# A change to a kernel

A Trainium2 kernel in raw Bass for eight cores. Each change is traced through the code before it is run; then its result is given, and at the end why.

## The inputs

The reference program's inputs, by name, type and shape, before any split over the cores:

~~~text
L0_attn_hidden_states: float32 [8, 4096, 1024]
L0_attn_q_w: float32 [1024, 1024]
L0_attn_k_w: float32 [256, 1024]
L0_attn_v_w: float32 [256, 1024]
L0_attn_o_w: float32 [1024, 1024]
L0_attn_dw_r: float32 [1024, 1, 7]
L0_attn_pw_r: float32 [1024, 1024]
L0_attn_dw_i: float32 [1024, 1, 7]
L0_attn_pw_i: float32 [1024, 1024]
L0_attn_gate_w: float32 [1024, 1024]
L0_attn_alpha_raw: float32 [1]
L0_ffn_w_fc: float32 [4096, 1024]
L0_ffn_b_fc: float32 [4096]
L0_ffn_w_proj: float32 [1024, 4096]
L0_ffn_b_proj: float32 [1024]
~~~

## The kernel

This version passes the check below. Parts that the changes do not touch are left out, as marked.

~~~python
import numpy as np
import ml_dtypes
import concourse.bass as bass
import concourse.mybir as mybir
from concourse.bass_utils import run_bass_kernel_spmd
from concourse.alu_op_type import AluOpType
from contextlib import ExitStack
F32 = mybir.dt.float32
BF16 = mybir.dt.bfloat16
I32 = mybir.dt.int32
I16 = mybir.dt.int16
AF = mybir.ActivationFunctionType
AX = mybir.AxisListType
N_TOK = 4096
D = 1024
C = 64
KS = 7
HID = 4096
NSUB = 32
NT = 16
TT = 256
NG = 4
LR = 29
LI = 28
NL = (LR, LI)
EXPMASK = 0x7F800000
RS_K = float(257 << 23)
TINY = 1e-37
# ... lines 29 to 68 left out
NW_ATT = 10
SEQ = (list(range(10)) + [10, 16, 17, 18, 19, 20] + [11, 21, 22, 23, 24, 25]
       + [12, 26, 27, 28, 29, 30] + [13, 31, 14, 15])
NSEQ = 32
POS0 = [10, 16, 22, 28]
POS_FC = [SEQ.index(16 + m) for m in range(16)]
def build_program():
    nc = bass.Bass("TRN2", target_bir_lowering=False,
                   dynamic_dma_scratch_size=16384)
    def din(name, shape, dtype):
        return nc.dram_tensor(name, list(shape), dtype, kind="ExternalInput").ap()
# ... lines 80 to 87 left out
    dw_h = din("dw", (128, 112), F32)
    alpha_h = din("alpha128", (128, 1), F32)
    bfcP_h = din("bfcP", (128, 32), F32)
    bpj_h = din("bpj128", (128, D), F32)
    wfcP_h = din("wfcP", (16 * 128, 2048), F32)
    wpjP_h = din("wpjP", (16 * 128, 2048), F32)
    Fp_h = din("Fp", (128, 128), BF16)
    Wr_h = din("Wr", (116, 256), BF16)
    Wi_h = din("Wi", (116, 256), BF16)
    Wl_h = din("Wl", (128, 512), BF16)
    I128b_h = din("I128b", (128, 128), BF16)
    NegI_h = din("NegI", (128, 128), BF16)
    mask_h = din("maskc", (128, 128), BF16)
    Sel_h = din("Sel", (128, 64 * LR), BF16)
    out_h = nc.dram_tensor("out", [N_TOK, D], F32, kind="ExternalOutput").ap()
    s_s = nc.dram_tensor("s_s", [N_TOK, D], F32, kind="Internal").ap()
    wfc_s = nc.dram_tensor("wfc_s", [16, 128, 2048], BF16, kind="Internal").ap()
    wpj_s = nc.dram_tensor("wpj_s", [16, 128, 2048], BF16, kind="Internal").ap()
    es = ExitStack()
    def sem(name):
        return es.enter_context(nc.semaphore("s_" + name))
    cst_ld = sem("cst_ld")
    v_cst = sem("v_cst")
    x_ld = [sem("x_ld%d" % k) for k in range(4)]
    v_var = sem("v_var")
    p_rstd = sem("p_rstd")
    v_st = sem("v_st")
    s_xnb = sem("s_xnb")
    t_dft = sem("t_dft")
    s_ev = sem("s_ev")
    qw_ld = sem("qw_ld")
    kv_ld = sem("kv_ld")
    gw_ld = sem("gw_ld")
    ow_ld = sem("ow_ld")
    pw_ld = sem("pw_ld")
    v_gm = sem("v_gm")
    v_one = sem("v_one")
    p_dw = sem("p_dw")
    t_q = sem("t_q")
    s_q = sem("s_q")
    t_k = sem("t_k")
    v_k = sem("v_k")
    t_v = sem("t_v")
    v_v = sem("v_v")
    t_gate = sem("t_gate")
    s_gate = sem("s_gate")
    v_ghl = sem("v_ghl")
    v_xl2 = sem("v_xl2")
    t_sc = sem("t_sc")
    v_max = sem("v_max")
    s_exp = sem("s_exp")
    t_tr = sem("t_tr")
    s_pt = sem("s_pt")
    t_pv = sem("t_pv")
    v_ob = sem("v_ob")
    t_ot = sem("t_ot")
    s_ot = sem("s_ot")
    t_op = sem("t_op")
    s_lo = sem("s_lo")
    v_hz = sem("v_hz")
    t_conv = sem("t_conv")
    s_conv = sem("s_conv")
    t_gbc = sem("t_gbc")
    s_gbc = sem("s_gbc")
    t_pw = sem("t_pw")
    v_h = sem("v_h")
    t_y = sem("t_y")
    s_s2 = sem("s_s2")
    ss_st = [sem("ss_st0"), sem("ss_st1")]
    wst_ld = [sem("wst_ld0"), sem("wst_ld1")]
    wq_st = [sem("wq_st0"), sem("wq_st1")]
    wf_ld = [sem("wf_ld%d" % k) for k in range(4)]
    wp_ld = sem("wp_ld")
    v_wfree = sem("v_wfree")
    v_wq = sem("v_wq")
    t_wtr = sem("t_wtr")
    s_wev = sem("s_wev")
    xa_ld = sem("xa_ld")
    v_xfree = sem("v_xfree")
    v_xq = sem("v_xq")
    t_xtr = sem("t_xtr")
    s_xev = sem("s_xev")
    t_fc = sem("t_fc")
    s_gelu = sem("s_gelu")
    v_int = sem("v_int")
    v_hq = sem("v_hq")
    t_pjc = sem("t_pjc")
    v_y = sem("v_y")
    s_th = sem("s_th")
    v_u = sem("v_u")
    sx_ld = sem("sx_ld")
    v_out = sem("v_out")
    out_st = sem("out_st")
    def sb(name, shape, dtype, stack):
        return stack.enter_context(nc.sbuf_tensor(name, list(shape), dtype))
    I128b = sb("I128b_sb", (128, 128), BF16, es)
    cst = sb("cst", (128, 4), F32, es)
    mean_t = sb("mean_t", (128, NSUB), F32, es)
    rstd_t = sb("rstd_t", (128, NSUB), F32, es)
    nmr_t = sb("nmr_t", (128, NSUB), F32, es)
    bfc_t = sb("bfc_t", (128, 32), F32, es)
    psA = es.enter_context(nc.psum_tensor("psA", [128, 2048], F32))
    psB = es.enter_context(nc.psum_tensor("psB", [128, 2048], F32))
    es_f = ExitStack()
    WfcT = sb("WfcT", (128, 16 * 2048), BF16, es_f)
    gap = sb("gap", (128, 256), F32, es_f)
    WpjT = sb("WpjT", (128, 16 * 2048), BF16, es_f)
    h_t = sb("h_t", (128, 32 * TT), F32, es_f)
    hq_t = sb("hq_t", (128, 32 * TT), BF16, es_f)
    acc_t = sb("acc_t", (128, 512), F32, es_f)
    scb_t = sb("scb_t", (128, 256), BF16, es_f)
    am32 = sb("am32", (128, 32), F32, es_f)
    sc32 = sb("sc32", (128, 32), F32, es_f)
    rs32 = sb("rs32", (128, 32), I32, es_f)
    xa_t = sb("xa_t", (128, 1024), F32, es_f)
    xi_t = sb("xi_t", (128, 1024), BF16, es_f)
    xqT_t = sb("xqT_t", (128, 8 * TT), BF16, es_f)
    s_t = sb("s_t", (128, 1024), F32, es_f)
    x2_t = sb("x2_t", (128, 1024), F32, es_f)
    th_t = sb("th_t", (128, 1024), F32, es_f)
    bpj_t = sb("bpj_t", (128, 1024), F32, es_f)
    es_f.close()
    esM = ExitStack()
    cp_r = sb("cp_r", (128, 8 * 64 * LR), BF16, esM)
    cp_i = sb("cp_i", (128, 8 * 64 * LI), BF16, esM)
    XlTb = sb("XlTb", (128, 8 * 512), BF16, esM)
    pwr = sb("pwr_sb", (128, 8 * D), BF16, esM)
    pwi = sb("pwi_sb", (128, 8 * D), BF16, esM)
    es_ln = ExitStack()
    xt = sb("xt", (128, 4096), F32, es_ln)
    xnb_t = sb("xnb_t", (128, 2048), BF16, es_ln)
    bns = sb("bns", (128, 24), F32, es_ln)
    mv = sb("mv", (128, 4), F32, es_ln)
    es_ln.close()
    es_c = ExitStack()
    QT = sb("QT", (128, 8 * 512), BF16, es_c)
    KT = sb("KT", (128, 2 * 512), BF16, es_c)
    V1 = sb("V1", (128, 16 * 65), BF16, es_c)
    GmT = sb("GmT", (128, 8 * 128), BF16, es_c)
    es_g = ExitStack()
    g32 = sb("g32", (128, D), F32, es_g)
    gtop = sb("gtop", (128, D), BF16, es_g)
    es_g.close()
    Pex = sb("Pex", (128, 2 * 1536), BF16, es_c)
    PT = sb("PT", (128, 1536), BF16, es_c)
    Ob = sb("Ob", (128, 512), BF16, es_c)
    mx = sb("mx", (128, 16), F32, es_c)
    nb = sb("nb", (128, 16), F32, es_c)
    rc = sb("rc", (128, 8), F32, es_c)
    es_c.close()
    dwdg = sb("dwdg", (128, 112 * 128), BF16, esM)
    Lo = sb("Lo", (128, 4 * D), BF16, esM)
    es_b = ExitStack()
    Hbr = sb("Hbr", (128, 8 * 16 * LR), BF16, es_b)
    Hbi = sb("Hbi", (128, 8 * 16 * LR), BF16, es_b)
    Hg = sb("Hg", (128, 4 * D), BF16, es_b)
    gbc = sb("gbc", (128, D), F32, es_b)
    s_ring = sb("s_ring", (128, 2 * D), F32, es_b)
    es_b.close()
    qw = sb("qw_sb", (128, 8 * D), BF16, esM)
    kvw = sb("kvw_sb", (128, 16 * 256), BF16, esM)
    ow = sb("ow_sb", (128, 8 * D), BF16, esM)
    wst = sb("wst", (128, 2 * 2048), F32, esM)
    wq = sb("wq", (128, 2 * 2048), BF16, esM)
    wam = sb("wam", (128, 64), F32, esM)
    wrs = sb("wrs", (128, 64), I32, esM)
    wsc = sb("wsc", (128, 64), BF16, esM)
    Ghl = sb("Ghl", (128, D), BF16, esM)
    Fp = sb("Fp_sb", (128, 128), BF16, esM)
    Wr = sb("Wr_sb", (128, 256), BF16, esM)
    Wi = sb("Wi_sb", (128, 256), BF16, esM)
    Wl = sb("Wl_sb", (128, 512), BF16, esM)
    NegI = sb("NegI_sb", (128, 128), BF16, esM)
    maskb = sb("maskb", (128, 128), BF16, esM)
    Sel = sb("Sel_sb", (128, 64 * LR), BF16, esM)
    dw_t = sb("dw_t", (128, 112), F32, esM)
    alpha_t = sb("alpha_t", (128, 1), F32, esM)
    alpha_sg = sb("alpha_sg", (128, 1), F32, esM)
    esM.close()
    def OT(col, w):
        return qw.ap()[:, col:col + w]
    XL2 = kvw
    def bankA(k, w=512):
        return psA.ap()[:, 512 * k:512 * k + w]
    def bankB(k, w=512):
        return psB.ap()[:, 512 * k:512 * k + w]
    def half(t, k):
        return t.ap()[:, 1024 * (k % 2):1024 * (k % 2) + 1024]
    def quarter(t, k):
        return t.ap()[:, 1024 * (k % 4):1024 * (k % 4) + 1024]
    def dft_slot(n):
        ps = psA if n % 4 < 2 else psB
        return ps.ap()[:, 1024 * (n % 2):1024 * (n % 2) + 1024]
    def dwdg_ap(comp, j, dblk):
        off = 128 * (dblk + 8 * (j + 7 * comp))
        return dwdg.ap()[:, off:off + 128]
    def wstage(n):
        return wst.ap()[:, 2048 * (n % 2):2048 * (n % 2) + 2048]
    def wqs(n):
        return wq.ap()[:, 2048 * (n % 2):2048 * (n % 2) + 2048]
    def wsrc(u):
        if u >= 16:
            return wfcP_h[128 * (u - 16):128 * (u - 15), :]
        return wpjP_h[128 * u:128 * u + 128, :]
    def wdst(u):
        if u >= 16:
            return wfc_s[u - 16]
        return wpj_s[u]
    def blk3(ap):
        return ap.rearrange("p (nb k) -> p nb k", k=32)
    def bc32(ap):
        return ap.unsqueeze(2).broadcast_to([128, 32, 32])
    def tok3(ap, w):
        return ap.rearrange("p (t k) -> p t k", k=w)
    NCST = 11
    def sync_program(e):
        e.dma_start(out=quarter(xt, 0), in_=x_h[0:128, :]).then_inc(x_ld[0], 16)
        e.dma_start(out=quarter(xt, 1), in_=x_h[128:256, :]).then_inc(x_ld[1], 16)
        e.dma_start(out=Fp.ap(), in_=Fp_h).then_inc(cst_ld, 16)
        e.dma_start(out=quarter(xt, 2), in_=x_h[256:384, :]).then_inc(x_ld[2], 16)
        e.dma_start(out=quarter(xt, 3), in_=x_h[384:512, :]).then_inc(x_ld[3], 16)
        e.dma_start(out=I128b.ap(), in_=I128b_h).then_inc(cst_ld, 16)
        e.dma_start(out=bfc_t.ap(), in_=bfcP_h).then_inc(cst_ld, 16)
        e.dma_start(out=Wr.ap()[0:116, :], in_=Wr_h).then_inc(cst_ld, 16)
        e.dma_start(out=Wi.ap()[0:116, :], in_=Wi_h).then_inc(cst_ld, 16)
        e.dma_start(out=Wl.ap(), in_=Wl_h).then_inc(cst_ld, 16)
        e.dma_start(out=NegI.ap(), in_=NegI_h).then_inc(cst_ld, 16)
        e.dma_start(out=maskb.ap(), in_=mask_h).then_inc(cst_ld, 16)
        e.dma_start(out=Sel.ap(), in_=Sel_h).then_inc(cst_ld, 16)
        e.dma_start(out=dw_t.ap(), in_=dw_h).then_inc(cst_ld, 16)
        e.dma_start(out=alpha_t.ap(), in_=alpha_h).then_inc(cst_ld, 16)
        for n in range(4, NSUB):
            e.wait_ge(s_xnb, n - 3)
            e.dma_start(out=quarter(xt, n), in_=x_h[128 * n:128 * n + 128, :]) \
                .then_inc(x_ld[n % 4], 16)
        load_wu(e, 0)
        load_wu(e, 1)
        for n in range(POS_FC[15]):
            load_wu(e, n + 2)
            store_wu(e, n)
        load_wu(e, POS_FC[15] + 2)
        store_wu(e, POS_FC[15])
        e.wait_ge(t_conv, 64)
        for b in range(4):
            for m in range(4 * b, 4 * b + 4):
                e.wait_ge(wq_st[POS_FC[m] % 2], 16 * (POS_FC[m] // 2 + 1))
            e.dma_start(out=WfcT.ap()[:, 8192 * b:8192 * b + 8192].rearrange(
                "p (u x) -> p u x", u=4), in_=wfc_s[4 * b:4 * b + 4].rearrange(
                "u p x -> p u x")).then_inc(wf_ld[b], 16)
        for n in range(POS_FC[15] + 1, NSEQ):
            store_wu(e, n)
        load_x(e, 0)
        load_x(e, 1)
        e.wait_ge(wq_st[0], 16 * NSEQ // 2)
        e.wait_ge(wq_st[1], 16 * NSEQ // 2)
        e.wait_ge(t_y, NSUB)
        for b in range(4):
            e.dma_start(out=WpjT.ap()[:, 8192 * b:8192 * b + 8192].rearrange(
                "p (u x) -> p u x", u=4), in_=wpj_s[4 * b:4 * b + 4].rearrange(
                "u p x -> p u x")).then_inc(wp_ld, 16)
        e.dma_start(out=bpj_t.ap(), in_=bpj_h).then_inc(cst_ld, 16)
        e.wait_ge(ss_st[0], 16 * NSUB // 2)
        e.wait_ge(ss_st[1], 16 * NSUB // 2)
        load_sx(e, 0)
        load_x(e, 2)
        load_x(e, 3)
        for i in range(NT):
            if i + 2 < NT:
                load_x(e, 2 * i + 4)
            if i >= 1:
                store_out(e, 2 * i - 2)
                load_sx(e, 2 * i - 1)
                store_out(e, 2 * i - 1)
                load_sx(e, 2 * i)
            if i + 2 < NT:
                load_x(e, 2 * i + 5)
        store_out(e, NSUB - 2)
        load_sx(e, NSUB - 1)
        store_out(e, NSUB - 1)
        e.wait_ge(out_st, 16 * NSUB)
    def load_wu(e, n):
        if n >= NSEQ:
            return
        if n >= 2:
            e.wait_ge(v_wfree, n - 1)
        e.dma_start(out=wstage(n), in_=wsrc(SEQ[n])).then_inc(wst_ld[n % 2], 16)
    def store_wu(e, n):
        u = SEQ[n]
        if u >= 16:
            e.wait_ge(s_wev, u - 15)
        else:
            e.wait_ge(v_wq, n + 1)
        e.dma_start(out=wdst(u), in_=wqs(n)).then_inc(wq_st[n % 2], 16)
    def load_x(e, n):
        if n == 0:
            e.wait_ge(v_wfree, NSEQ)
        else:
            e.wait_ge(v_xfree, n)
        e.dma_start(out=xa_t.ap(), in_=x_h[128 * n:128 * n + 128, :]).then_inc(xa_ld, 16)
    def load_sx(e, n):
        if n >= 1:
            e.wait_ge(out_st, 16 * n)
        e.dma_start(out=s_t.ap(), in_=s_s[128 * n:128 * n + 128, :]).then_inc(sx_ld, 16)
        e.dma_start(out=x2_t.ap(), in_=x_h[128 * n:128 * n + 128, :]).then_inc(sx_ld, 16)
    def store_out(e, n):
        e.wait_ge(v_out, n + 1)
        e.dma_start(out=out_h[128 * n:128 * n + 128, :], in_=s_t.ap()).then_inc(out_st, 16)
    def load_w(e, dst, src, w, sm):
        e.dma_start(out=dst.rearrange("p (k o) -> p k o", o=w),
                    in_=src.rearrange("(k p) o -> p k o", p=128)).then_inc(sm, 16)
    def gpsimd_program(e):
        load_w(e, qw.ap(), qwT_h, D, qw_ld)
        load_w(e, kvw.ap()[:, 0:2048], kwT_h, 256, kv_ld)
        load_w(e, kvw.ap()[:, 2048:4096], vwT_h, 256, kv_ld)
        load_w(e, pwi.ap(), gwT_h, D, gw_ld)
        e.wait_ge(v_cst, 1)
        for n in range(NSUB):
            e.wait_ge(v_var, n + 1)
            e.tensor_tensor(rstd_t.ap()[:, n:n + 1], rstd_t.ap()[:, n:n + 1],
                            cst.ap()[:, 1:2], op=AluOpType.pow).then_inc(p_rstd, 1)
        load_w(e, ow.ap(), owT_h, D, ow_ld)
        load_w(e, pwr.ap(), pwrT_h, D, pw_ld)
        e.wait_ge(t_gate, 1)
        load_w(e, pwi.ap(), pwiT_h, D, pw_ld)
        e.wait_ge(cst_ld, 16 * NCST)
        e.wait_ge(t_ot, 8)
        for comp in range(2):
            for dblk in range(8):
                for j in range(KS):
                    c = dblk + 8 * (j + KS * comp)
                    last = e.tensor_scalar(dwdg_ap(comp, j, dblk), I128b.ap(),
                                           dw_t.ap()[:, c:c + 1], None, op0=AluOpType.mult)
                last.then_inc(p_dw, 1)
        for n in range(NSUB):
            e.wait_ge(s_s2, n + 1)
            e.dma_start(out=s_s[128 * n:128 * n + 128, :], in_=half(s_ring, n)) \
                .then_inc(ss_st[n % 2], 16)
        e.wait_ge(ss_st[0], 16 * NSUB // 2)
        e.wait_ge(ss_st[1], 16 * NSUB // 2)
    def pe_dft(e, n):
        e.wait_ge(s_xnb, n + 1)
        if n >= 4:
            e.wait_ge(s_ev, n - 3)
        sl = dft_slot(n)
        for dblk in range(8):
            last = e.matmul(sl[:, 128 * dblk:128 * dblk + 128],
                            half(xnb_t, n)[:, 128 * dblk:128 * dblk + 128],
                            Fp.ap(), start=True, stop=True)
        last.then_inc(t_dft, 1)
    def pe_qkv(e):
        e.wait_ge(s_ev, NSUB)
        e.wait_ge(qw_ld, 16)
        for i in range(8):
            if i >= 4:
                e.wait_ge(s_q, i - 3)
            for k in range(8):
                last = e.matmul(bankA(i % 4), qw.ap()[:, D * k + 128 * i:D * k + 128 * i + 128],
                                XlTb.ap()[:, 512 * k:512 * k + 512],
                                start=(k == 0), stop=(k == 7))
            last.then_inc(t_q, 1)
        e.wait_ge(kv_ld, 32)
        for i in range(2):
            for k in range(8):
                last = e.matmul(bankB(i), kvw.ap()[:, 256 * k + 128 * i:256 * k + 128 * i + 128],
                                XlTb.ap()[:, 512 * k:512 * k + 512],
                                start=(k == 0), stop=(k == 7))
            last.then_inc(t_k, 1)
        for cm in range(4):
            for k in range(8):
                last = e.matmul(bankB(2 + cm // 2)[:, 256 * (cm % 2):256 * (cm % 2) + 256],
                                XlTb.ap()[:, 512 * k + 128 * cm:512 * k + 128 * cm + 128],
                                kvw.ap()[:, 2048 + 256 * k:2048 + 256 * k + 256],
                                start=(k == 0), stop=(k == 7))
            if cm % 2 == 1:
                last.then_inc(t_v, 1)
    def pe_gate(e):
        e.wait_ge(gw_ld, 16)
        e.wait_ge(v_gm, 1)
        e.wait_ge(v_k, 2)
        for hf in range(2):
            for k in range(8):
                last = e.matmul(bankB(hf), GmT.ap()[:, 128 * k:128 * k + 128],
                                pwi.ap()[:, D * k + 512 * hf:D * k + 512 * hf + 512],
                                start=(k == 0), stop=(k == 7))
        last.then_inc(t_gate, 1)
    def pe_scores(e, b):
        comp, tp = b // 4, b % 4
        if b == 0:
            e.wait_ge(s_q, 8)
            e.wait_ge(v_k, 2)
        else:
            e.wait_ge(s_exp, b)
        for hb in range(4):
            i = 2 * tp + hb // 2
            r = slice(64 * (hb % 2), 64 * (hb % 2) + 64)
            bk = bankA(hb)
            qa = 512 * i + 256 * comp
            ka = 512 * (i // 4) + 256 * comp
            e.matmul(bk[:, 0:128], QT.ap()[r, qa:qa + 128], KT.ap()[r, ka:ka + 128],
                     start=True, stop=False)
            e.matmul(bk[:, 0:128], I128b.ap(), maskb.ap(), start=False, stop=True)
            e.matmul(bk[:, 128:384], QT.ap()[r, qa + 128:qa + 256], KT.ap()[r, ka:ka + 256],
                     start=True, stop=False)
            last = e.matmul(bk[:, 256:384], I128b.ap(), maskb.ap(), start=False, stop=True)
        last.then_inc(t_sc, 1)
    def pe_ptr(e, b):
        e.wait_ge(s_exp, b + 1)
        if b == 0:
            e.wait_ge(s_gate, 1)
        else:
            e.wait_ge(s_pt, b)
        for z in range(12):
            last = e.transpose(psB.ap().bitcast(BF16)[:, 128 * z:128 * z + 128],
                               Pex.ap()[:, 1536 * (b % 2) + 128 * z:
                                        1536 * (b % 2) + 128 * z + 128], I128b.ap())
        last.then_inc(t_tr, 1)
    def pe_pv(e, b):
        comp, tp = b // 4, b % 4
        e.wait_ge(s_pt, b + 1)
        if b == 0:
            e.wait_ge(v_v, 2)
            e.wait_ge(v_one, 1)
        else:
            e.wait_ge(s_ot, b)
        for hb in range(4):
            kv = 2 * (tp // 2) + hb % 2
            v0 = 65 * (8 * comp + kv)
            v1 = 65 * (8 * comp + 4 + kv)
            p0 = 384 * hb
            o = slice(65 * hb, 65 * hb + 65)
# ... lines 518 to 524 left out
    def pe_otr(e, b):
        e.wait_ge(v_ob, b + 1)
        for qh in range(2):
            for i2 in range(2):
                c = 2 * (512 * (2 + qh) + 384) + 128 * i2
                last = e.transpose(psB.ap().bitcast(BF16)[:, c:c + 128],
                                   Ob.ap()[:, 256 * qh + 128 * i2:256 * qh + 128 * i2 + 128],
                                   I128b.ap())
        last.then_inc(t_ot, 1)
# ... lines 534 to 552 left out
    def pe_conv(e, g, z):
# ... lines 554 to 563 left out
        L = NL[comp]
# ... lines 565 to 571 left out
    def pe_gbc(e, k):
        if k >= 1:
            e.wait_ge(s_gbc, k)
        if k >= 2:
            e.wait_ge(s_s2, 2 * k - 2)
        for hf in range(2):
            last = e.matmul(bankB(2 + hf)[0:116, :], Sel.ap()[:, 116 * k:116 * k + 116],
                            Ghl.ap()[:, 512 * hf:512 * hf + 512], start=True, stop=True)
        last.then_inc(t_gbc, 1)
# ... lines 581 to 657 left out
    def pe_wtr(e, m):
        n = POS_FC[m]
        e.wait_ge(v_wq, n + 1)
        if m >= 1:
            e.wait_ge(s_wev, m)
        for z in range(16):
            last = e.transpose(psA.ap().bitcast(BF16)[:, 128 * z:128 * z + 128],
                               wqs(n)[:, 128 * z:128 * z + 128], I128b.ap())
        last.then_inc(t_wtr, 1)
    def pe_xtr(e, n):
        e.wait_ge(v_xq, n + 1)
        a = n % 2
        if n == 0:
            e.wait_ge(s_wev, 16)
        if n == 1:
            e.wait_ge(v_h, 31)
        for s in range(8):
            last = e.matmul(psA.ap()[:, 1024 * a + 128 * s:1024 * a + 128 * s + 128],
                            xi_t.ap()[:, 128 * s:128 * s + 128], I128b.ap(),
                            start=True, stop=True)
        last.then_inc(t_xtr, 1)
# ... lines 679 to 728 left out
    def dve_scales32(e):
        e.drain()
        e.tensor_scalar_max(am32.ap(), am32.ap(), TINY)
        e.drain()
        e.tensor_scalar(am32.ap().bitcast(I32), am32.ap().bitcast(I32), EXPMASK, None,
                        op0=AluOpType.bitwise_and)
        e.drain()
        e.tensor_scalar_mul(sc32.ap(), am32.ap(), 0.125)
        e.tensor_scalar(rs32.ap(), am32.ap().bitcast(I32), -1.0, RS_K,
                        op0=AluOpType.mult, op1=AluOpType.add)
        e.drain()
    def dve_w(e, j):
        n, part = j // 3, j % 3
# ... lines 742 to 752 left out
            src, dsti, dst = tok3(st, 64), tok3(wi, 64), tok3(wqs(n), 64)
            rsb = rs.unsqueeze(1).broadcast_to([128, 32, 64])
            scb = wsc.ap().unsqueeze(1).broadcast_to([128, 32, 64])
        if part == 0:
            e.wait_ge(wst_ld[n % 2], 16 * (n // 2 + 1))
            e.tensor_reduce(wam.ap(), red, axis=AX.X, op=AluOpType.max,
                            apply_absolute_value=True)
        elif part == 1:
            e.drain()
            e.tensor_scalar_max(wam.ap(), wam.ap(), TINY)
            e.drain()
            e.tensor_scalar(wam.ap().bitcast(I32), wam.ap().bitcast(I32), EXPMASK, None,
                            op0=AluOpType.bitwise_and)
            e.drain()
            e.tensor_scalar_mul(wsc.ap(), wam.ap(), 0.125)
            e.tensor_scalar(wrs.ap(), wam.ap().bitcast(I32), -1.0, RS_K,
                            op0=AluOpType.mult, op1=AluOpType.add)
            e.drain()
            if n >= 2:
                e.wait_ge(wq_st[n % 2], 16 * (n // 2))
            e.tensor_tensor(dsti, src, rsb, op=AluOpType.mult).then_inc(v_wfree, 1)
        else:
            e.drain()
            e.tensor_tensor(dst, dsti, scb, op=AluOpType.mult).then_inc(v_wq, 1)
    def dve_wu(e, n):
        for part in range(3):
            dve_w(e, 3 * n + part)
    def dve_xq(e, n):
        e.wait_ge(xa_ld, 16 * (n + 1))
        e.tensor_scalar(xa_t.ap(), xa_t.ap(), mean_t.ap()[:, n:n + 1],
                        rstd_t.ap()[:, n:n + 1], op0=AluOpType.subtract,
                        op1=AluOpType.mult)
        e.drain()
        e.tensor_reduce(am32.ap(), blk3(xa_t.ap()), axis=AX.X, op=AluOpType.max,
                        apply_absolute_value=True)
        dve_scales32(e)
        if n >= 1:
            e.wait_ge(t_xtr, n)
        xi = xi_t.ap().bitcast(I16)
        e.tensor_tensor(blk3(xi), blk3(xa_t.ap()), bc32(rs32.ap().bitcast(F32)),
                        op=AluOpType.mult).then_inc(v_xfree, 1)
        e.drain()
        e.tensor_tensor(blk3(xi_t.ap()), blk3(xi), bc32(sc32.ap()),
                        op=AluOpType.mult).then_inc(v_xq, 1)
    def dve_amax(e, i, c):
        a = acc_t.ap()
        e.wait_ge(s_gelu, 16 * i + 4 * c + 4)
        src = h_t.ap()[:, 2048 * c:2048 * c + 2048].rearrange("p (t k) -> p k t", k=TT)
        e.drain()
        e.tensor_reduce(a[:, 0:256] if c == 0 else a[:, 256:512], src, axis=AX.X,
                        op=AluOpType.max, apply_absolute_value=True)
        if c in (1, 2):
            e.drain()
            e.tensor_tensor(a[:, 0:256], a[:, 0:256], a[:, 256:512], op=AluOpType.max)
    def dve_hscales(e):
        a = acc_t.ap()
        e.drain()
        e.scalar_tensor_tensor(a[:, 0:256], a[:, 0:256], TINY, a[:, 256:512],
                               op0=AluOpType.max, op1=AluOpType.max)
        e.drain()
        e.tensor_scalar(a[:, 256:512].bitcast(I32), a[:, 0:256].bitcast(I32), EXPMASK, None,
                        op0=AluOpType.bitwise_and)
        e.drain()
        e.tensor_scalar_mul(scb_t.ap(), a[:, 256:512], 0.125)
        e.tensor_scalar(a[:, 0:256].bitcast(I32), a[:, 256:512].bitcast(I32), -1.0, RS_K,
                        op0=AluOpType.mult, op1=AluOpType.add)
        e.drain()
    def dve_hq(e, i, c):
        sl = slice(2048 * c, 2048 * c + 2048)
        if i >= 1:
            e.wait_ge(t_pjc, 4 * i - 4 + c + 1)
        hi = hq_t.ap()[:, sl].bitcast(I16)
        e.tensor_tensor(tok3(hi, TT), tok3(h_t.ap()[:, sl], TT),
                        acc_t.ap()[:, 0:256].unsqueeze(1).broadcast_to([128, 8, TT]),
                        op=AluOpType.mult).then_inc(v_int, 1)
        e.drain()
        e.tensor_tensor(tok3(hq_t.ap()[:, sl], TT), tok3(hi, TT),
                        scb_t.ap().unsqueeze(1).broadcast_to([128, 8, TT]),
                        op=AluOpType.mult).then_inc(v_hq, 1)
    def psy(n):
        return psB.ap()[:, 1024 * (n % 2):1024 * (n % 2) + 1024]
    def dve_y(e, n):
        e.wait_ge(t_pjc, 4 * (n // 2) + 4)
        e.scalar_tensor_tensor(psy(n), psy(n), 0.5, bpj_t.ap(), op0=AluOpType.mult,
                               op1=AluOpType.add).then_inc(v_y, 1)
    def dve_u(e, n):
        e.wait_ge(s_th, n + 1)
        e.scalar_tensor_tensor(th_t.ap(), th_t.ap(), 1.0, psy(n), op0=AluOpType.add,
                               op1=AluOpType.mult).then_inc(v_u, 1)
        e.drain()
    def dve_t1(e, n):
        e.wait_ge(sx_ld, 32 * (n + 1))
        e.scalar_tensor_tensor(s_t.ap(), x2_t.ap(), rstd_t.ap()[:, n:n + 1], s_t.ap(),
                               op0=AluOpType.mult, op1=AluOpType.add)
    def dve_v(e, n):
        e.scalar_tensor_tensor(s_t.ap(), s_t.ap(), nmr_t.ap()[:, n:n + 1], th_t.ap(),
                               op0=AluOpType.add, op1=AluOpType.mult)
        e.drain()
    def dve_o(e, n):
        e.tensor_tensor(s_t.ap(), s_t.ap(), x2_t.ap(), op=AluOpType.add) \
            .then_inc(v_out, 1)
    def dve_ffn(e):
        dve_xq(e, 2)
        e.wait_ge(cst_ld, 16 * (NCST + 1))
        e.tensor_scalar_mul(bpj_t.ap(), bpj_t.ap(), 0.5)
        for c in range(4):
            dve_amax(e, 0, c)
        dve_hscales(e)
        dve_hq(e, 0, 0)
        dve_xq(e, 3)
        for c in range(1, 4):
            dve_hq(e, 0, c)
        for i in range(NT):
            for q in range(16):
                if i + 1 < NT and q % 4 == 3:
                    dve_amax(e, i + 1, q // 4)
                if i >= 1:
                    n = 2 * i - 2
                    if q == 0:
                        dve_y(e, n)
                        dve_y(e, n + 1)
                    if q == 3:
                        dve_u(e, n)
                        dve_t1(e, n)
                        e.drain()
                    if q == 4:
                        dve_v(e, n)
                    if q == 5:
                        dve_o(e, n)
                    if q == 11:
                        dve_u(e, n + 1)
                        dve_t1(e, n + 1)
                        e.drain()
                    if q == 12:
                        dve_v(e, n + 1)
                    if q == 13:
                        dve_o(e, n + 1)
            if i + 2 < NT:
                dve_xq(e, 2 * i + 4)
            if i + 1 < NT:
                dve_hscales(e)
                dve_hq(e, i + 1, 0)
            if i + 2 < NT:
                dve_xq(e, 2 * i + 5)
            if i + 1 < NT:
                for c in range(1, 4):
                    dve_hq(e, i + 1, c)
        for n in (NSUB - 2, NSUB - 1):
            dve_y(e, n)
        for n in (NSUB - 2, NSUB - 1):
            dve_u(e, n)
            dve_t1(e, n)
            e.drain()
            dve_v(e, n)
            dve_o(e, n)
    def dve_nmr(e, n):
        e.wait_ge(p_rstd, n + 1)
        e.scalar_tensor_tensor(nmr_t.ap()[:, n:n + 1], mean_t.ap()[:, n:n + 1], -1.0,
                               rstd_t.ap()[:, n:n + 1], op0=AluOpType.mult,
                               op1=AluOpType.mult).then_inc(v_st, 1)
    def dve_ln(e, n):
        lo = 12 * (n % 2)
        xs = quarter(xt, n)
        m2 = mv.ap()[:, 2 * (n % 2):2 * (n % 2) + 2]
        e.wait_ge(x_ld[n % 4], 16 * (n // 4 + 1))
        e.bn_stats(bns.ap()[:, lo:lo + 6], xs[:, 0:512])
        e.bn_stats(bns.ap()[:, lo + 6:lo + 12], xs[:, 512:1024])
        e.drain()
        e.bn_aggr(m2, bns.ap()[:, lo:lo + 12])
        e.drain()
        e.tensor_copy(mean_t.ap()[:, n:n + 1], m2[:, 0:1])
        e.tensor_scalar_add(rstd_t.ap()[:, n:n + 1], m2[:, 1:2], 1e-5).then_inc(v_var, 1)
        if n >= 1:
            dve_nmr(e, n - 1)
    def dve_kv_evac(e):
        for i in range(2):
            e.wait_ge(t_k, i + 1)
            e.tensor_copy(KT.ap()[:, 512 * i:512 * i + 512], bankB(i)).then_inc(v_k, 1)
        for i in range(2):
            e.wait_ge(t_v, i + 1)
            dst = V1.ap()[:, 520 * i:520 * i + 520].rearrange(
                "p (h w) -> p h w", w=65)[:, :, 0:64]
            e.tensor_copy(dst, tok3(bankB(2 + i), 64)).then_inc(v_v, 1)
        x4 = XlTb.ap().rearrange("p (k c g r) -> p k c g r", k=8, c=2, r=32)
        y4 = XL2.ap().rearrange("p (k g c r) -> p k g c r", k=8, c=2, r=32)
        for c in range(2):
            last = e.tensor_copy(y4[:, :, :, c, :], x4[:, :, c, :, :])
        last.then_inc(v_xl2, 1)
    def dve_ghl(e):
        e.wait_ge(s_gate, 1)
        e.tensor_copy(Ghl.ap()[0:64, :], g32.ap()[0:64, :])
        e.tensor_copy(gtop.ap()[64:128, :], g32.ap()[64:128, :])
        e.drain()
        e.tensor_tensor(Ghl.ap()[64:128, :], g32.ap()[64:128, :], gtop.ap()[64:128, :],
                        op=AluOpType.subtract).then_inc(v_ghl, 1)
    def dve_max(e, b):
        e.wait_ge(t_sc, b + 1)
        m = mx.ap()[:, 8 * (b % 2):8 * (b % 2) + 8]
        s3 = tok3(psA.ap(), 512)
        e.tensor_reduce(m[:, 0:4], s3[:, :, 0:128], axis=AX.X, op=AluOpType.max)
        e.tensor_reduce(m[:, 4:8], s3[:, :, 128:384], axis=AX.X, op=AluOpType.max)
        e.drain()
        e.tensor_scalar_mul(nb.ap()[:, 8 * (b % 2):8 * (b % 2) + 8], m, -0.125) \
            .then_inc(v_max, 1)
    def dve_norm(e, b):
        e.wait_ge(t_pv, b + 1)
        if b >= 1:
            e.wait_ge(t_ot, b)
        o3 = [bankB(2 + qh)[:, 0:260].rearrange("p (h w) -> p h w", w=65) for qh in range(2)]
        for qh in range(2):
            e.reciprocal(rc.ap()[:, 4 * qh:4 * qh + 4].unsqueeze(2), o3[qh][:, :, 64:65])
        e.drain()
        for qh in range(2):
            last = e.tensor_tensor(tok3(Ob.ap()[:, 256 * qh:256 * qh + 256], 64),
                                   o3[qh][:, :, 0:64],
                                   rc.ap()[:, 4 * qh:4 * qh + 4].unsqueeze(2)
                                   .broadcast_to([128, 4, 64]), op=AluOpType.mult)
        last.then_inc(v_ob, 1)
        e.drain()
    def dve_gate_h(e, k, comp):
        ps = psA.ap()[0:116, 1024:2048] if comp == 0 else psB.ap()[0:116, 0:1024]
        e.wait_ge(t_pw, 2 * k + comp + 1)
        e.wait_ge(s_gbc, k + 1)
        if k >= 2:
            e.wait_ge(t_y, 2 * k - 2)
        h0 = 2 * D * (k % 2) + D * comp
        e.tensor_tensor(Hg.ap()[0:116, h0:h0 + D], ps, gbc.ap()[0:116, :],
                        op=AluOpType.mult).then_inc(v_h, 1)
    def vector_program(e):
        e.memset(cst.ap()[:, 1:2], -0.5).then_inc(v_cst, 1)
        e.memset(XlTb.ap().rearrange("p (k c t m) -> p k c t m", k=8, c=2, m=4)
                 [:, :, 1, :, 0:1], 0.0)
        for n in range(NSUB):
            dve_ln(e, n)
        dve_nmr(e, NSUB - 1)
        e.wait_ge(s_ev, NSUB)
        x0 = XlTb.ap().rearrange("p (k c t m) -> p k c t m", k=8, c=2, m=4)[:, :, 0, :, 0]
        gm = GmT.ap().rearrange("p (k r t) -> p k r t", k=8, r=2)
        for r in range(2):
            last = e.tensor_copy(gm[:, :, r, :], x0)
        last.then_inc(v_gm, 1)
        e.memset(V1.ap().rearrange("p (h w) -> p h w", w=65)[:, :, 64:65], 1.0) \
            .then_inc(v_one, 1)
        dve_wu(e, 0)
        dve_wu(e, 1)
# ... lines 998 to 1030 left out
    def act_xnb(e, n):
        e.wait_ge(v_st, n + 1)
        if n >= 2:
            e.wait_ge(t_dft, n - 1)
        e.activation(half(xnb_t, n), quarter(xt, n), AF.Identity,
                     bias=nmr_t.ap()[:, n:n + 1],
                     scale=rstd_t.ap()[:, n:n + 1]).then_inc(s_xnb, 1)
    def act_ev(e, n):
        e.wait_ge(t_dft, n + 1)
        src = dft_slot(n).rearrange("p (k c m) -> p k c m", k=8, c=2)
        hr = cp_r.ap().rearrange("p (k c l) -> p k c l", k=8, l=LR)[:, :, 2 * n:2 * n + 2, :]
        hi = cp_i.ap().rearrange("p (k c l) -> p k c l", k=8, l=LI)[:, :, 2 * n:2 * n + 2, :]
        xl = XlTb.ap().rearrange("p (k c t m) -> p k c t m", k=8, c=2, m=4)[
            :, :, :, 2 * n:2 * n + 2, :]
        e.copy(hr, src[:, :, :, 4:33])
        e.copy(hi, src[:, :, :, 36:64])
        e.copy(xl[:, :, 0, :, :], src[:, :, :, 0:4])
        e.copy(xl[:, :, 1, :, 1:4], src[:, :, :, 33:36]).then_inc(s_ev, 1)
    def act_exp(e, b):
        e.wait_ge(v_max, b + 1)
        if b == 0:
            e.wait_ge(v_ghl, 1)
        if b >= 2:
            e.wait_ge(t_tr, b - 1)
        for hb in range(4):
            p0 = 1536 * (b % 2) + 384 * hb
            e.activation(Pex.ap()[:, p0:p0 + 128], bankA(hb)[:, 0:128], AF.Exp, scale=0.125,
                         bias=nb.ap()[:, 8 * (b % 2) + hb:8 * (b % 2) + hb + 1])
            last = e.activation(Pex.ap()[:, p0 + 128:p0 + 384], bankA(hb)[:, 128:384], AF.Exp,
                                scale=0.125,
                                bias=nb.ap()[:, 8 * (b % 2) + 4 + hb:8 * (b % 2) + 5 + hb])
        last.then_inc(s_exp, 1)
    def act_pt(e, b):
        e.wait_ge(t_tr, b + 1)
        if b >= 1:
            e.wait_ge(t_pv, b)
        e.copy(PT.ap(), psB.ap().bitcast(BF16)[:, 0:1536]).then_inc(s_pt, 1)
    def act_ot(e, b):
        comp, tp = b // 4, b % 4
        e.wait_ge(t_ot, b + 1)
        ot = OT(1024 * tp, 1024).rearrange("p (t g c r) -> p t g c r", t=2, g=8, c=2)
        for qh in range(2):
            c = 2 * (512 * (2 + qh) + 384)
            src = psB.ap().bitcast(BF16)[:, c:c + 256].rearrange(
                "p (t g r) -> p t g r", t=2, r=32)
            last = e.copy(ot[:, :, 4 * qh:4 * qh + 4, comp, :], src)
        last.then_inc(s_ot, 1)
    def act_conv(e, g, z):
        comp, dblk = z // 8, z % 8
        n = 16 * g + z
        L = NL[comp]
        e.wait_ge(t_conv, n + 1)
        if z == 0 and g >= 1:
            e.wait_ge(t_pw, 8 * g)
        if n == 8:
            e.wait_ge(v_hz, 1)
        dst = (Hbr if comp == 0 else Hbi).ap()[:, 16 * LR * dblk:16 * LR * dblk + 16 * LR] \
            .rearrange("p (c l) -> p c l", l=LR)[:, :, 0:L]
        src = bankA(n % 2)[:, 0:16 * LR].rearrange("p (c l) -> p c l", l=LR)[:, :, 0:L]
        e.activation(dst, src, AF.Gelu).then_inc(s_conv, 1)
    def act_wev(e, m):
        e.wait_ge(t_wtr, m + 1)
        e.copy(wqs(POS_FC[m]), psA.ap().bitcast(BF16)[:, 0:2048]).then_inc(s_wev, 1)
    def act_gbc(e, k):
        e.wait_ge(t_gbc, k + 1)
        if k >= 1:
            e.wait_ge(v_h, 2 * k)
        e.copy(gbc.ap()[0:116, :], psB.ap()[0:116, 1024:2048]).then_inc(s_gbc, 1)
    def act_s(e, n):
        e.wait_ge(t_y, n + 1)
        if n >= 2:
            e.wait_ge(ss_st[n % 2], 16 * (n // 2))
        e.copy(half(s_ring, n), psB.ap()[:, 1024:2048]).then_inc(s_s2, 1)
    def act_xev(e, n):
        a = n % 2
        e.wait_ge(t_xtr, n + 1)
        if n == 0:
            e.wait_ge(wq_st[0], 16 * NSEQ // 2)
        for b in range(2):
            last = e.copy(tok3(xqT_t.ap(), TT)[:, 4 * b:4 * b + 4, 128 * a:128 * a + 128],
                          tok3(psA.ap()[:, 1024 * a + 512 * b:1024 * a + 512 * b + 512], 128))
        last.then_inc(s_xev, 1)
    def act_gelu(e, i, q):
        e.wait_ge(t_fc, 16 * i + q + 1)
        if i >= 1:
            e.wait_ge(v_int, 4 * i - 4 + q // 4 + 1)
        for r in range(2):
            t = 2 * q + r
            last = e.activation(h_t.ap()[:, TT * t:TT * t + TT],
                                psA.ap()[:, 512 * (q % 4) + TT * r:
                                         512 * (q % 4) + TT * r + TT],
                                AF.Gelu, bias=bfc_t.ap()[:, t:t + 1])
        last.then_inc(s_gelu, 1)
    def act_th(e, n):
        e.wait_ge(v_y, n + 1)
        if n >= 1:
            e.wait_ge(v_out, n)
        e.activation(th_t.ap(), psy(n), AF.Tanh).then_inc(s_th, 1)
    def act_ffn(e):
        e.wait_ge(ss_st[0], 16 * NSUB // 2)
        e.wait_ge(ss_st[1], 16 * NSUB // 2)
        for q in range(16):
            act_gelu(e, 0, q)
        act_xev(e, 2)
        act_xev(e, 3)
        for i in range(NT):
            for q in range(16):
                if i + 1 < NT:
                    act_gelu(e, i + 1, q)
                if i >= 1:
                    if q == 1:
                        act_th(e, 2 * i - 2)
                    if q == 8:
                        act_th(e, 2 * i - 1)
            if i + 2 < NT:
                act_xev(e, 2 * i + 4)
                act_xev(e, 2 * i + 5)
        act_th(e, NSUB - 2)
        act_th(e, NSUB - 1)
    def scalar_program(e):
        act_xnb(e, 0)
        for n in range(NSUB):
            if n + 1 < NSUB:
                act_xnb(e, n + 1)
            act_ev(e, n)
        e.wait_ge(cst_ld, 16 * NCST)
        for i in range(8):
            e.wait_ge(t_q, i + 1)
            e.copy(QT.ap()[:, 512 * i:512 * i + 512], bankA(i % 4)).then_inc(s_q, 1)
        e.activation(alpha_sg.ap(), alpha_t.ap(), AF.Sigmoid)
        e.wait_ge(t_gate, 1)
        e.activation(g32.ap(), psB.ap()[:, 0:1024], AF.Sigmoid, scale=1.0 / 64.0) \
            .then_inc(s_gate, 1)
        act_exp(e, 0)
        for b in range(8):
            act_pt(e, b)
            if b + 1 < 8:
                act_exp(e, b + 1)
            act_ot(e, b)
        for mt in range(4):
            e.wait_ge(t_op, mt + 1)
            e.activation(Lo.ap()[:, D * mt:D * mt + D],
                         psA.ap()[:, 1024 * (mt % 2):1024 * (mt % 2) + 1024], AF.Copy,
                         scale=alpha_sg.ap()[:, 0:1]).then_inc(s_lo, 1)
        for g in range(NG):
            for z in range(16):
                act_conv(e, g, z)
                if g >= 1 and z in (3, 7):
                    act_s(e, 8 * g - 2 + z // 4)
            for q in range(4):
                k = 4 * g + q
                act_gbc(e, k)
                if q >= 1:
                    act_s(e, 2 * k - 2)
                else:
                    act_wev(e, 5 * g)
                if k == 15:
                    act_xev(e, 0)
                if q >= 1:
                    act_s(e, 2 * k - 1)
                if g < 3:
                    act_wev(e, 5 * g + 1 + q)
        act_s(e, NSUB - 2)
        act_s(e, NSUB - 1)
        act_xev(e, 1)
        act_ffn(e)
    with nc.Block() as block:
        @block.sync
        def _(e):
            sync_program(e)
        @block.gpsimd
        def _(e):
            gpsimd_program(e)
        @block.tensor
        def _(e):
            tensor_program(e)
        @block.vector
        def _(e):
            vector_program(e)
        @block.scalar
        def _(e):
            scalar_program(e)
    es.close()
    return nc
def kernel(L0_attn_hidden_states, L0_attn_q_w, L0_attn_k_w, L0_attn_v_w,
           L0_attn_o_w, L0_attn_dw_r, L0_attn_pw_r, L0_attn_dw_i, L0_attn_pw_i,
           L0_attn_gate_w, L0_attn_alpha_raw, L0_ffn_w_fc, L0_ffn_b_fc,
# ... lines 1218 to 1262 left out
~~~

## The check

Each version is built for the chip and then run in the instruction-level simulator with its race detector on. The run must end, and the outputs must be finite and agree with the reference within bounds. A version can fail by a data race, a semaphore race, a deadlock, NaN or inf, wrong values, a read of memory that it has not written, or a refusal by the build. The simulator fills memory that was never written with NaN and refuses most reads of bytes that still belong to an earlier tile. The race detector takes semaphore waits and drains, with what follows from them, as order. Queue order serves between TensorE's matmuls and transposes, except in the row-tile case below; on another engine it does not order a compute instruction's write after an earlier compute instruction's read, whatever the distance. It also counts as data races, when nothing orders them, two engines on one PSUM bank and 32-partition quadrant, reads included; two matmuls from different row tiles of one tiling mode into one bank and quadrant; and two Pool instructions in which different Q7 cores both read or both write the same 16 partitions, the cores being counted from each operand's start partition. A wait on an engine's compute instruction covers its earlier compute instructions. Most reads of SBUF or PSUM bytes last written under another tensor's name are refused, padding included.

## Change 1, to the kernel above

~~~diff
--- before.py
+++ after.py
@@ -175,6 +175,7 @@
     v_y = sem("v_y")
     s_th = sem("s_th")
     v_u = sem("v_u")
+    p_t1 = sem("p_t1")
     sx_ld = sem("sx_ld")
     v_out = sem("v_out")
     out_st = sem("out_st")
@@ -424,6 +425,10 @@
                 .then_inc(ss_st[n % 2], 16)
         e.wait_ge(ss_st[0], 16 * NSUB // 2)
         e.wait_ge(ss_st[1], 16 * NSUB // 2)
+        for n in range(NSUB):
+            e.wait_ge(sx_ld, 32 * (n + 1))
+            e.scalar_tensor_tensor(s_t.ap(), x2_t.ap(), rstd_t.ap()[:, n:n + 1], s_t.ap(),
+                                   op0=AluOpType.mult, op1=AluOpType.add).then_inc(p_t1, 1)
     def pe_dft(e, n):
         e.wait_ge(s_xnb, n + 1)
         if n >= 4:
@@ -840,11 +845,8 @@
         e.scalar_tensor_tensor(th_t.ap(), th_t.ap(), 1.0, psy(n), op0=AluOpType.add,
                                op1=AluOpType.mult).then_inc(v_u, 1)
         e.drain()
-    def dve_t1(e, n):
-        e.wait_ge(sx_ld, 32 * (n + 1))
-        e.scalar_tensor_tensor(s_t.ap(), x2_t.ap(), rstd_t.ap()[:, n:n + 1], s_t.ap(),
-                               op0=AluOpType.mult, op1=AluOpType.add)
     def dve_v(e, n):
+        e.wait_ge(p_t1, n + 1)
         e.scalar_tensor_tensor(s_t.ap(), s_t.ap(), nmr_t.ap()[:, n:n + 1], th_t.ap(),
                                op0=AluOpType.add, op1=AluOpType.mult)
         e.drain()
@@ -873,16 +875,12 @@
                         dve_y(e, n + 1)
                     if q == 3:
                         dve_u(e, n)
-                        dve_t1(e, n)
-                        e.drain()
                     if q == 4:
                         dve_v(e, n)
                     if q == 5:
                         dve_o(e, n)
                     if q == 11:
                         dve_u(e, n + 1)
-                        dve_t1(e, n + 1)
-                        e.drain()
                     if q == 12:
                         dve_v(e, n + 1)
                     if q == 13:
@@ -901,8 +899,6 @@
             dve_y(e, n)
         for n in (NSUB - 2, NSUB - 1):
             dve_u(e, n)
-            dve_t1(e, n)
-            e.drain()
             dve_v(e, n)
             dve_o(e, n)
     def dve_nmr(e, n):
~~~

### Trace

1. The diff, hunk by hunk.
 - Hunk 1 adds one semaphore, `p_t1`.
 - Hunk 2 adds a 32-trip loop at the end of `gpsimd_program`: wait `sx_ld`, then `scalar_tensor_tensor` over `s_t`, `x2_t` and `rstd_t[:, n:n+1]`, then increment `p_t1`.
 - Hunk 3 deletes `dve_t1` with its `sx_ld` wait and opens `dve_v` with `e.wait_ge(p_t1, n + 1)`.
 - Hunk 4 removes two `dve_t1` calls and two drains from the steady loop of `dve_ffn`, at q = 3 and q = 11.
 - Hunk 5 removes the call and the drain from the tail loop. No shape, PSUM bank or allocation changes.

2. `p_t1`: one Pool instruction increments it by 1, and only `dve_v` waits on it. The listing's semaphores number roughly 115, and the Trainium skill's overview page gives 256 per NeuronCore. The value n+1 can be met only by the first n+1 Pool instructions of the loop. The wait for n+1 is therefore unambiguous.

3. Operand legality on Pool. All operands are SBUF: `s_t` and `x2_t` are (128, 1024) F32, `rstd_t` is (128, 32) F32, and the scalar is a [128, 1] column. None lies in PSUM, which Pool may not touch. Pool already runs `e.tensor_scalar(... dw_t.ap()[:, c:c + 1] ...)`, with a pointer scalar, and a two-input `tensor_tensor`. Is the three-operand form accepted on this engine? The Trainium skill does not list a Pool refusal for it, nor an explicit permission. Mult and add are ordinary arithmetic, the dtypes are uniform, and every start partition is 0. This remains a small residual doubt about the builder.

4. First trip, n = 0. Sync waits both `ss_st` at 256, then `load_sx(e, 0)` issues two DMAs, each adding 16 to `sx_ld`. Pool waits `sx_ld` ≥ 32, so both have landed in full. Could later DMAs fill the count early? `load_sx(e, 1)` begins with `e.wait_ge(out_st, 16)`, and that store waits `v_out` ≥ 1, which follows `dve_v(0)`, which waits `p_t1` ≥ 1. So `sx_ld` stays at 32 until Pool's trip 0 is complete. No mixed increments are possible.

5. Middle trip, n = 15. Pool waits `sx_ld` ≥ 512 and writes `s_t`; `p_t1` becomes 16. `dve_v(15)` waits 16, reads `s_t`, `nmr_t` and `th_t`, and writes `s_t`. Its drain follows, then `dve_o(15)` reads `s_t` and `x2_t`, writes `s_t`, and gives `v_out` = 16. `store_out(15)` waits 16; `load_sx(16)` waits `out_st` ≥ 256. That count needs all sixteen stores complete, since only one store is in flight at a time. Then both tiles are reloaded and `sx_ld` reaches 544, which releases Pool's trip 16.

6. Does anything overwrite `s_t` or `x2_t` while Pool still reads? The only overwriters are `dve_v` and `dve_o`, behind `p_t1`, and the next loads, behind `out_st`, hence behind `dve_v` and `p_t1`. The Pool increment is attached to the instruction, and the GPSIMD page of the Trainium skill says a writing instruction completes when its data has landed in SBUF, for all eight cores. The wait in `dve_v` therefore covers every core's share.

7. DVE dropped its `sx_ld` wait, yet `dve_o` still reads `x2_t` straight from the DMA. Is that read ordered? `sx_ld` ≥ 32(n+1) precedes Pool's instruction, whose completion gives `p_t1` = n+1, and `dve_o` is behind that wait on DVE. The order passes through transitively, and the two engines' waits carry it.

8. `rstd_t` on Pool. DVE writes column n as variance plus epsilon, Pool rewrites it by `pow`, and `p_rstd` signals. Is the new Pool read ordered after that Pool write? Consecutive Pool instructions are no barrier, as the GPSIMD page warns. Here, however, `dve_nmr` waits `p_rstd`, `act_xnb` waits `v_st`, and the later chain through `s_xnb`, `s_s2` and `ss_st` reaches the `sx_ld` wait. Cores also touch their own 16 partitions, all from start partition 0. The semaphore route gives order for all 32 columns.

9. Pool instruction against Pool instruction. Trip n+1 reads and writes `s_t` after trip n wrote it. The path from trip n runs `p_t1`, `dve_v`, `v_out`, store, `out_st`, load, `sx_ld`; trip n+1 waits there. The preceding Pool work includes the `s_ring` DMAs and the `dwdg` writes. The waits `ss_st` ≥ 256 finish those DMAs, and `sx_ld` lies after the same waits on sync.

10. Names and reuse of bytes. `s_t` and `x2_t` lie in `es_f`, over bytes that `esM` also uses. Who writes them first under their own names? `load_sx(0)` does, unchanged in place, and Pool reads only after its count. `rstd_t` lies in `es`, outside the overlay. No stale name is read.

11. Removed drains. The old drain after `dve_t1` ordered its `s_t` write before `dve_v`; the semaphore takes that over. Did it also order `dve_u`'s `th_t` write before `dve_v`? `dve_u` keeps its own `e.drain()` after `then_inc(v_u, 1)`, so yes without it. At q = 7 and q = 15 `dve_amax` opens with its wait and a drain before the reduce; at q = 3 it runs before `dve_u`. The `acc_t` hazards are therefore served by their own drains. After q = 13, `dve_xq` and `dve_hscales` likewise contain their own drains before dependent reuse.

12. `th_t` reuse: `act_th(n+1)` waits `v_out` ≥ n+1, after `dve_v(n)`, and `dve_u(n+1)` waits `s_th`. This is unaffected. `dve_v(n+1)` writing `s_t` after `dve_o(n)` read it is ordered through the store, the reload and `p_t1`.

13. Deadlock test. Pool reaches the new loop after `ss_st`, which is filled by its own 32 DMAs. Sync's `load_sx(0)` needs those counts, `t_y` and `wq_st`, none of which needs `p_t1`. In the tail, sync issues `store_out(30)`, `load_sx(31)`, `store_out(31)`. DVE processes 30: `p_t1` = 31, `v_out` = 31, then the store, the load, `sx_ld` = 1024, Pool's trip 31, `p_t1` = 32, `dve_v(31)`. At i = 1, q = 4, `dve_v(0)` waits for trip 0 and `dve_v(1)` at q = 12 needs `load_sx(1)`, which sync issues in the same i = 1 pass. One prior item, `load_x(6)` at i = 1, waits `v_xfree` ≥ 6. That comes from `dve_xq(5)`, which DVE runs at the end of i = 0, before any `dve_v`. Nothing circular appears.

14. Values. The expression is still `x2 * rstd + s` in fp32, in place at identical addresses. The shared DVE and Pool port can only delay, since it is a lock.

15. Weighing. `pe_ffn`, `tensor_program` and the omitted part of `vector_program` are unseen, but the printed edges settle the moved work. The riskiest new access is Pool's in-place write of `s_t` between the reload and `dve_v`; `e.wait_ge(sx_ld, 32 * (n + 1))` and `e.wait_ge(p_t1, n + 1)` close it on both sides. The leftover risk is a refusal of the instruction on Pool. The forecast is a pass.

Verdict before the run: it passes the check (chance of passing: 85 in 100).

### Result

The version was refused by the build.

~~~text
ValueError: I-754: Engine Pool is invalid for TensorScalarPtr instruction. Must be DVE. A scalar_tensor_tensor runs only on the Vector engine (DVE), and the compiler refuses the program. Use nc.vector.scalar_tensor_tensor
  line 1254, in kernel: nc = build_program()
  line 1197, in build_program: @block.gpsimd
  line 1199, in _: gpsimd_program(e)
  line 430, in gpsimd_program: e.scalar_tensor_tensor(s_t.ap(), x2_t.ap(), rstd_t.ap()[:, n:n + 1], s_t.ap(),
~~~

## Trying a fix

The build refuses `scalar_tensor_tensor` on Pool: the message calls it TensorScalarPtr and says it must be DVE. Line 430 is in `gpsimd_program`, in the loop the change added; 1199, 1197 and 1254 are its callers. Step 3 left exactly this as a doubt. No other printed Pool line uses the form. The repair must form `x2 * rstd + s` on Pool from `tensor_scalar` and `tensor_tensor`, already used there, while keeping `x2_t` intact for `dve_o`. The product needs scratch, and the (128, 1024) F32 kind takes 4096 bytes per partition, where roughly 1.3 KiB seem free. `gap`, 256 columns, has no printed user, so four chunks go through it. Here each Pool step waits on `p_t1` for its predecessor; `dve_v` then needs 8 counts per trip.

~~~diff
--- before.py
+++ after.py
@@ -428,6 +428,12 @@
         for n in range(NSUB):
             e.wait_ge(sx_ld, 32 * (n + 1))
-            e.scalar_tensor_tensor(s_t.ap(), x2_t.ap(), rstd_t.ap()[:, n:n + 1], s_t.ap(),
-                                   op0=AluOpType.mult, op1=AluOpType.add).then_inc(p_t1, 1)
+            for c in range(4):
+                sl = slice(256 * c, 256 * c + 256)
+                e.wait_ge(p_t1, 8 * n + 2 * c)
+                e.tensor_scalar(gap.ap(), x2_t.ap()[:, sl], rstd_t.ap()[:, n:n + 1], None,
+                                op0=AluOpType.mult).then_inc(p_t1, 1)
+                e.wait_ge(p_t1, 8 * n + 2 * c + 1)
+                e.tensor_tensor(s_t.ap()[:, sl], s_t.ap()[:, sl], gap.ap(),
+                                op=AluOpType.add).then_inc(p_t1, 1)
     def pe_dft(e, n):
         e.wait_ge(s_xnb, n + 1)
@@ -847,5 +853,5 @@
         e.drain()
     def dve_v(e, n):
-        e.wait_ge(p_t1, n + 1)
+        e.wait_ge(p_t1, 8 * n + 8)
         e.scalar_tensor_tensor(s_t.ap(), s_t.ap(), nmr_t.ap()[:, n:n + 1], th_t.ap(),
                                op0=AluOpType.add, op1=AluOpType.mult)
~~~

Both replacement operations already build on Pool. Every reuse of `gap` waits for its last reader, every add for its product, and `dve_v` for all eight counts; the total is 256. Nothing is allocated. By the printed sizes `gap` covers the tail of `XlTb`, whose printed uses end before `t_y`, and each read follows a write under the name `gap`. A left-out use of either tensor is the main risk, a small one. Chance of passing: 90 in 100.

The patched version passed the check.

The pass confirms that Pool may form the sum with `tensor_scalar` and `tensor_tensor`, handing over through `p_t1`; the patched version was not run on a chip. The patch cures the fault and keeps the whole move to Pool. It gives up the single instruction per trip for eight chained by waits. That `gap` is free rests on left-out lines; the pass bears it out for the check.

## Why change 1 failed

The deciding rule comes from the message: the build admits `scalar_tensor_tensor` on the Vector engine alone, whatever its operands. Order and counts play no part, because the call is refused while the program is being built. In the passing kernel the same statement stood in `dve_t1`, run by the Vector engine, and that placement protected it.

On a chip. The build refuses this version, so no program exists and nothing reaches a chip.

The trace in hindsight. Step 3 went wrong. It asked whether "the three-operand form" is accepted on Pool, then took "Mult and add are ordinary arithmetic" and the neighbouring `tensor_scalar` and `tensor_tensor` as reassurance. Those are different instructions: one takes one tensor and a scalar, the other two tensors and no scalar. Every printed `scalar_tensor_tensor` of the passing kernel is in a `dve_` function, while Pool's printed compute calls are only `tensor_tensor` and `tensor_scalar`. That pattern hinted at a restriction without proving it; knowledge of the builder's engine rule would have settled it. Step 15 then kept the refusal as leftover risk but forecast a pass.

Step 2 also miscounts: the listing creates 81 semaphores and the change makes 82, not "roughly 115". The conclusion that 256 suffices still holds. The failing version never ran, so its own counts were not tested. The patched version keeps the path of steps 4 to 7, from `sx_ld` through `p_t1` to `dve_v`, with eight counts per trip, and leaves out the same drains as step 11; it passed.

To carry over. When a change moves an instruction to another engine's queue, check that this exact instruction is allowed there before tracing semaphores. For `scalar_tensor_tensor`, legal `tensor_scalar` and `tensor_tensor` calls on Pool are no evidence, since the build admits it on DVE only.
